# A change to a kernel

A Trainium2 kernel in raw Bass. Each change is traced through the code before it is run; then its result is given, and at the end why.

## The inputs

From the reference program:

~~~python
kernel_name = 'mk_lm_tower_d1_tok_ids1024_r4_c0cdb6'
~~~

The reference program's inputs, by name, type and shape:

~~~text
x: int32 [4, 1024]
L0_tok_coeff_weight: float32 [50257, 4]
L0_tok_base_embed_weight: float32 [4, 256]
L0_tok_lang_bias: float32 [4, 256]
L0_attn_Wv: float32 [256, 256]
L0_attn_bv: float32 [256]
L0_attn_Wo: float32 [256, 256]
L0_attn_bo: float32 [256]
L0_ffn_moe_router: float32 [256, 8]
L0_ffn_moe_w13: float32 [8, 256, 1024]
L0_ffn_moe_w2: float32 [8, 512, 256]
~~~

## The kernel

This version passes the check below. Parts that the changes do not touch are left out, as marked.

~~~python
import math
from contextlib import ExitStack
import concourse.bass as bass
from concourse import mybir
F32 = mybir.dt.float32
BF16 = mybir.dt.bfloat16
F16 = mybir.dt.float16
I32 = mybir.dt.int32
U32 = mybir.dt.uint32
ALU = mybir.AluOpType
ACT = mybir.ActivationFunctionType
X = mybir.AxisListType.X
ds = bass.ds
P = 128
NBATCH, S, D = 4, 1024, 256
# ... lines 16 to 22 left out
E, FF = 8, 512
# ... lines 24 to 31 left out
NJ = D // DK
NR = S // NJ
ETILES = 2 * T // P + E
ECOLS = ETILES + 2
USUAL = ETILES - 4
SAFE = 40.0
XW = D + 2
DE = D + E
# ... lines 40 to 42 left out
XBUF = 4
WIDE, BUFS, RING = 3, 2, 4
EARLY = 3
# ... lines 46 to 50 left out
EPS = 1e-5
# ... lines 52 to 58 left out
        self.room, self.at = room, 0
# ... lines 60 to 74 left out
class Chain:
    def __init__(self, eng, sem):
        self.eng, self.sem, self.n = eng, sem, 0
    def __call__(self, instruction):
        self.n += 1
        instruction.then_inc(self.sem, 1)
        self.eng.wait_ge(self.sem, self.n)
def attention(g, ins, out, sem, tmp, early, late, initial):
# ... lines 83 to 90 left out
    head_i, head_mask, mmask = early("head_i", [P, 2, H], I32), early("head_mask", [P, 2, H]), early("mmask", [P, 2, H, NA])
    mod_i, mod_sel, tri_f = early("mod_i", [P, P], I32), early("mod_sel", [P, P]), early("tri_f", [P, P])
# ... lines 93 to 96 left out
    tmax, csum, tvar, tseed = late("tmax", [P, KT]), late("csum", [P, KT]), late("tvar", [P, KT]), late("tseed", [P, KT], I32)
# ... lines 98 to 116 left out
    qf = tmp("qf", [P, 2, S], BF16)
# ... lines 118 to 121 left out
    acc_s, rden = tmp("acc_s", [P, 512]), tmp("rden", [P, 4, 8])
    z, z_blk = tmp("z", [P, 2, 4, NJ // 2, NB]), tmp("z_blk", [P, 2, 2, P])
    h1s, xn, rows = tmp("h1s", [P, 2, 2, DE]), tmp("xn", [P, 2, D]), tmp("rows", [P, 2, 2, XW], I32)
    rows_h, rows_f = rows[:].bitcast(F16), rows[:].bitcast(F32)
    top, top_i, top_f = tmp("top", [P, 2, 8]), tmp("top_i", [P, 2, 8], U32), tmp("top_f", [P, 2, 2])
    picked, chosen = tmp("picked", [P, 4, E]), tmp("chosen", [P, 2, E], BF16)
    run = tmp("run", [P, 2, 2, E])
    place, prod = tmp("place", [P, 2, E]), tmp("prod", [P, 2, 2 * E])
    pos, pos_i = tmp("pos", [P, 4]), tmp("pos_i", [P, 2, 4], I32)
    stats, var, seed = tmp("stats", [P, 2, 6]), tmp("var_h", [P, 2]), tmp("seed", [P, 2], I32)
    mean, spread, y, t1 = tmp("mean", [P, 2]), tmp("spread", [P, 2]), tmp("y", [P, 2]), tmp("t1_h", [P, 2])
    moments = tmp("moments", [P, 2, 2])
    rstd, gap, even = tmp("rstd_h", [P, 2]), tmp("gap", [P, 2, 2, 2]), tmp("even", [P, 2])
    WB = 3
    count_i, tiles = tmp("count_i", [P, E], I32), tmp("tiles", [P, E])
    first = [tmp(f"first{i}", [P, E]) for i in range(4)]
    ahead, over, row = tmp("ahead", [P, E]), tmp("over", [P, 1]), tmp("row", [P, 1], I32)
    apart, apart_j, apart_i = tmp("apart", [P, NT, E]), tmp("apart_j", [P, NT]), tmp("apart_i", [P, 4], I32)
# ... lines 140 to 146 stand in the diff
    tmp.at = max(tmp.at, EXPERTS_ROOM)
    w_raw = tmp("w_raw", [P, WB, 2 * FF])
    row_hot = acc_s[:].rearrange("p (k r) -> p k r", k=4)
    tile_hot = z_blk[:].rearrange("p g k r -> p (g k r)")[:, 0:4 * ECOLS].rearrange("p (k t) -> p k t", k=4)
    u_mm, u_read, u_step, qf_ready = sem("u_mm"), sem("u_read"), sem("u_step"), sem("qf_ready")
    scores_ready, exp_done, summed = sem("scores_ready"), sem("exp_done"), sem("a_summed")
    acc_copied = sem("acc_copied")
    folded, fold_read, rden_step = sem("folded"), sem("fold_read"), sem("rden_step")
    blk_zeroed, z_turned, z_placed = sem("blk_zeroed"), sem("z_turned"), sem("z_placed")
    heads_ready = sem("heads_ready")
    h_mm, h_copied, chosen_ready = sem("h_mm"), sem("h_copied"), sem("chosen_ready")
    rank_mm, rank_read, pos_ready = sem("rank_mm"), sem("rank_read"), sem("pos_ready")
    gap_ready, gap_done, rows_ready = sem("gap_ready"), sem("gap_done"), sem("rows_ready")
    h_stored, x_stored = [sem("h_stored0"), sem("h_stored1")], [sem("x_stored0"), sem("x_stored1")]
    noted, dve_step = [sem("noted0"), sem("noted1")], sem("p_dve_step")
    w_in, w_hi, w_lo = [sem(f"w_in{k}") for k in range(WB)], sem("w_hi"), sem("w_lo")
    wo_in, blank_in, ex_in = sem("wo_in"), sem("blank_in"), sem("ex_in")
    router_mm, router_copied = sem("router_mm"), sem("router_copied")
# ... lines 165 to 171 stand in the diff
    BC, BCT, PROD, M5T, KMOV, MMASK = range(1, 7)
    ZT, TRI, TOT = 256, 288, 288 + 2 * E
    pieces = []
    for e in range(E):
        for c in range(2):
            pieces.append((w13[e, P * c:P * c + P, :], g.w13_p[:, 0, c, e, :], g.w13_p[:, 1, c, e, :]))
    for e in range(E):
        pieces.append((w2[e].rearrange("(c p) d -> p c d", p=P), g.w2_p[:, 0, :, e, :], g.w2_p[:, 1, :, e, :]))
    PAIRS = {(1, 0): 4, (2, 1): 5, (3, 12): 6, (3, 13): 7}
    LATE = HG
    W13 = 2 * E
    BESIDE = W13 + EARLY
    def raw(n):
        piece = w_raw[:, n % WB, :]
        return piece if n < W13 else piece.rearrange("p (c d) -> p c d", c=4)
    def pieces_of(grp):
        return range(BESIDE * grp // GROUPS, BESIDE * (grp + 1) // GROUPS)
# ... lines 189 to 192 left out
    def preparing(grp, step):
        batch = grp // HG + 1
        return batch if initial and grp % HG == step and batch < NBATCH else None
    def tile_of(grp, kk):
        return KT * (grp // HG) + 2 * (grp % HG) + kk
    def sync(sp):
        out_rows = out[0:T].rearrange("(t p) d -> p t d", p=P)
        x_rows = g.xrows.rearrange("(t p) d -> p t d", p=P)
        def load(n):
            if n >= WB:
                sp.wait_ge(w_lo, n - WB + 1)
            sp.dma_start(raw(n), pieces[n][0]).then_inc(w_in[n % WB], 16)
        def store_h(grp):
            t = tile_of(grp, 0)
            sp.wait_ge(h_copied, 2 * grp + 2)
            sp.dma_start(out_rows[:, t:t + 2], h1s[:, grp % 2, :, 0:D]).then_inc(h_stored[grp % 2], 16)
        def store_x(grp):
            t = tile_of(grp, 0)
            sp.wait_ge(rows_ready, grp + 1)
            sp.dma_start(x_rows[:, t:t + 2], rows[:, grp % 2]).then_inc(x_stored[grp % 2], 16)
# ... lines 213 to 235 left out
        if initial:
            weights_and_keys()
        for grp in range(GROUPS):
            for n in pieces_of(grp):
                load(n)
            if grp == 0:
                if initial:
                    heads_of_batches()
                    sp.wait_ge(consts_ready, 1)
                for n in range(TROWS // P):
                    sp.dma_start(g.table[P * n:P * n + P, :], g.blank[:]).then_inc(blank_in, 16)
            if grp >= 1:
# ... lines 248 to 254 stand in the diff
        store_x(GROUPS - 1)
        if initial:
            sp.wait_ge(heads_in, 16 * (NBATCH - 1))
        for k in range(2):
            sp.wait_ge(h_stored[k], 16 * (GROUPS // 2))
            sp.wait_ge(x_stored[k], 16 * (GROUPS // 2))
    def tensor(pe):
        def query_product(grp, half):
            n, b, hg = 2 * grp + half, grp // HG, grp % HG
            if n >= 1:
                pe.wait_ge(u_read, n)
            if initial and half == 0 and grp == 1:
# ... lines 267 to 270 left out
            if half == 0 and grp >= 2:
                pe.wait_ge(h_copied, 2 * (grp - 2) + 2)
            pe.matmul(PS[:, UB, :], g.krb[:, b % 2, P * hg:P * hg + P],
                      g.xq[:, S * b + 512 * half:S * b + 512 * half + 512], start=True, stop=True).then_inc(u_mm, 1)
        def scores(u):
            if u >= BUFS:
                pe.wait_ge(exp_done, u - BUFS + 1)
            for i, item in enumerate(unit_items(u)):
# ... lines 279 to 284 left out
                last = pe.matmul(PS[:, WIDE * (u % BUFS) + i, :], g.ak[r, k0:k0 + P],
                                 qf[r, grp % 2, 512 * c:512 * c + 512], start=True, stop=True)
            last.then_inc(scores_ready, 1)
        def sums(quad):
            grp, kt, c, _ = place_of(4 * quad)
# ... lines 290 to 299 left out
        def fold(grp):
# ... lines 301 to 314 left out
            for i in range(4):
                last = pe.matmul(PS[:, UB, 64 * i:64 * i + 64], acc_s[:, P * i:P * i + P],
                                 g.fold_sel[:], start=True, stop=True)
            last.then_inc(folded, 1)
        def turn(grp):
            pe.wait_ge(fold_read, grp + 1)
            for kk in range(2):
                last = pe.transpose(PS[0:NR, UB, ZT + P * kk:ZT + P * kk + P],
                                    z[:, grp % 2, 2 * kk:2 * kk + 2].rearrange("p h j n -> p (h j n)"), g.ident[:])
            last.then_inc(z_turned, 1)
        def tile_rows(grp, kk):
            t = tile_of(grp, kk)
# ... lines 327 to 332 left out
            if kk == 0:
                pe.wait_ge(z_placed, grp + 1)
            else:
                pe.wait_ge(h_copied, 2 * grp + 1)
            pe.matmul(PS[:, UB, 0:DE], g.xT[0:XROWS, P * t:P * t + P], g.resid[:], start=True, stop=False)
            pe.matmul(PS[:, UB, 0:DE], z_blk[:, grp % 2, kk, :], g.pair[:, t % KT, :], start=False, stop=True).then_inc(h_mm, 1)
        def last_residuals():
            for kk in range(2):
                t = tile_of(LAST, kk)
                pe.matmul(PS[:, kk, 0:DE], g.xT[0:XROWS, P * t:P * t + P], g.resid[:], start=True, stop=False)
        def last_rows():
            pe.wait_ge(z_placed, LAST + 1)
            for kk in range(2):
                t = tile_of(LAST, kk)
                pe.matmul(PS[:, kk, 0:DE], z_blk[:, LAST % 2, kk, :], g.pair[:, t % KT, :], start=False, stop=True).then_inc(h_mm, 1)
        def slot_table():
            pe.wait_ge(hot_ready, 1)
            for k in range(4):
                pe.matmul(PS[:, 0, 0:ECOLS], row_hot[:, k, :], tile_hot[:, k, :], start=k == 0, stop=False)
            pe.wait_ge(table_copied, 1)
            pe.matmul(PS[:, 0, 0:ECOLS], table_f[:], g.ident[:, 0:ECOLS], start=False, stop=True).then_inc(table_turned, 1)
# ... lines 354 to 455 left out
        def again(n, bank):
            for _ in range(n):
                pe.matmul(PS[:, bank, :], kmov[:, 0, 0:4].rearrange("p h r -> p (h r)"),
                          kmov[:, 1].rearrange("p h r -> p (h r)"), start=True, stop=True)
        def keys_again(n):
            for _ in range(n):
# ... lines 462 to 465 left out
        def after(quad):
# ... lines 467 to 480 left out
            second = f + 4 if grp == LAST else f + 6
# ... lines 482 to 502 left out
            if at == (10 if grp == LAST else 14) and grp >= 1:
# ... lines 504 to 557 left out
        fold(LAST)
        turn(LAST)
        last_rows()
        rank(LAST)
        slot_table()
        pe.wait_ge(near_ready, 1)
        pe.matmul(PS[0:1, 5, 0:1], near_p[:], g.ones[:, 0:1], start=True, stop=True).then_inc(near_mm, 1)
        for n in range(12):
            pe.matmul(PS[:, 0, :], g.ones_b[:], g.ak[:, 0:512], start=True, stop=True)
    def gpsimd(pool):
        def low(n):
            pool.wait_ge(w_hi, n + 1)
            pool.tensor_tensor(pieces[n][2], raw(n), pieces[n][1], ALU.subtract).then_inc(w_lo, 1)
        def note(grp):
            pool.wait_ge(pos_ready, grp + (2 if grp < LATE else 1))
            for k in range(2):
                for kk in range(2):
                    pool.indirect_dma_start(g.slots, bass.IndirectOffsetOnAxis(
# ... lines 576 to 581 stand in the diff
                                        bass.IndirectOffsetOnAxis(g.xi[:, t:t + 1].bitcast(U32), 0)).then_inc(gathered[batch], 16)
        def values(batch):
            pool.wait_ge(xtok_ready, batch + 1)
            for c in range(2):
                last = pool.tensor_copy(g.va[:, KT * batch:KT * batch + KT, c, 8 * c:8 * c + NA], xa)
            last.then_inc(va_ready, 1)
        split = Chain(pool, sem("a_pool_split"))
        def tokens_split(batch):
            slots = ak_one[:, :, 0:NSPLIT * NA].rearrange("p t (s n) -> p t s n", n=NA)
            def twice(src):
                return src.unsqueeze(2).to_broadcast([P, KT, 2, NA])
            pool.wait_ge(ak_mm, batch)
            pool.tensor_copy(slots[:, :, 5], xa)
            split(pool.tensor_copy(slots[:, :, 0:4:3], twice(xa)))
            split(pool.tensor_tensor(a_res[:, 0], xa, slots[:, :, 0], ALU.subtract))
            split(pool.tensor_copy(slots[:, :, 1:5:3], twice(a_res[:, 0])))
            split(pool.tensor_tensor(a_res[:, 1], a_res[:, 0], slots[:, :, 1], ALU.subtract))
# ... lines 599 to 604 left out
        def constants():
            step = Chain(pool, pool_step)
            own_head = g.xT[0:H, 0:S]
            step(pool.memset(g.xT[0:XR0, 0:S], 0.0))
            step(pool.memset(own_head, 1.0))
            step(pool.affine_select(own_head, own_head, [[1, S]], ALU.is_ge, 0.0, 0, -NR))
            pool.affine_select(own_head, own_head, [[-1, S]], ALU.is_ge, 0.0, NR - 1, NR).then_inc(heads_ready, 1)
            step(pool.memset(g.fold_sel[:], 0.0))
            picks = g.fold_sel[:].rearrange("p (c s r) -> p c s r", c=2, s=4)
            step(pool.affine_select(picks, picks, [[-8, 2], [-32, 4], [-1, 8]], ALU.not_equal, 1.0, 0, 1))
            step(pool.affine_select(tri_f[:], g.ones[:], [[1, P]], ALU.is_gt, 0.0, 0, -1))
            step(pool.tensor_copy(g.tri_b[:], tri_f[:]))
            step(pool.memset(g.ones_b[:], 1.0))
            step(pool.iota(g.iota_i[:], [[1, P]], 0, 0))
            step(pool.tensor_copy(g.iota_r[:], g.iota_i[:]))
            step(pool.iota(g.iota_i[:, 0:E], [[S * NBATCH, E]], 0, 0))
            step(pool.tensor_copy(g.expert_base[:], g.iota_i[:, 0:E]))
            step(pool.iota(g.iota_i[:, 0:ECOLS], [[0, ECOLS // 2], [2 * P, 2]], 2 * T, 2))
            step(pool.tensor_copy(g.spare_row[:], g.iota_i[:, 0:ECOLS]))
            step(pool.iota(g.pair_no[:], [[2 * P, NT], [1, 2]], 0, 2))
            step(pool.memset(g.blank[:], 4 * T))
            pool.sem_inc(consts_ready, 1)
# ... lines 627 to 642 left out
        for grp in range(GROUPS):
            if preparing(grp, 2) is not None:
                values(preparing(grp, 2))
                tokens_split(preparing(grp, 2))
            if preparing(grp, 3) is not None:
                queries(preparing(grp, 3))
            if initial and grp == GROUPS - HG:
                pool.wait_ge(krb_ready, NBATCH)
            for noted_grp in range(GROUPS - 2):
                if grp == noted_grp + (3 if noted_grp < LATE else 2):
                    note(noted_grp)
            for n in pieces_of(grp):
                pool.wait_ge(w_in[n % WB], 16 * (n // WB + 1))
# ... lines 656 to 663 stand in the diff
        pool.indirect_dma_start(table_s[:], None, g.table,
                                bass.IndirectOffsetOnAxis(row[:].bitcast(U32), 0),
                                bounds_check=TROWS - 1, oob_is_err=True).then_inc(table_in, 16)
        pool.wait_ge(idx_ready, 1)
# ... lines 668 to 677 stand in the diff
        def gap_exp(grp):
            act.wait_ge(gap_ready, grp + 1)
            act.activation(gap[:, grp % 2, 1, :], gap[:, grp % 2, 0, :], ACT.Exp).then_inc(gap_done, 1)
        def high(n):
            act.wait_ge(w_in[n % WB], 16 * (n // WB + 1))
            act.copy(pieces[n][1], raw(n)).then_inc(w_hi, 1)
        def exponents(batch):
            act.wait_ge(submax, batch + 1)
            act.activation(g.cw[:, KT * batch:KT * batch + KT], g.cw[:, KT * batch:KT * batch + KT], ACT.Exp).then_inc(exped, 1)
        def first_tokens():
            act.wait_ge(dve_out, BC)
            act.activation(g.warm[0:1, 0:1], g.ident[0:1, 0:1], ACT.Exp)
            exponents(0)
# ... lines 691 to 716 left out
            if u in token_units:
                exponents(token_units[u])
        gap_exp(GROUPS - 2)
        act.wait_ge(summed, ITEMS // 4)
        act.wait_ge(w_hi, BESIDE)
        for n in range(BESIDE, BESIDE + WB):
            high(n)
        act.wait_ge(scaled, 1)
        for kk in range(2):
            last = act.activation(xn[:, kk, :], h1s[:, LAST % 2, kk, 0:D], ACT.Identity, bias=mean[:, kk:kk + 1], scale=rstd[:, kk:kk + 1])
        last.then_inc(halved, 1)
        act.wait_ge(halved, 1)
# ... lines 729 to 736 stand in the diff
            n = 2 * grp + half
            dve.wait_ge(u_mm, n + 1)
            dve.tensor_copy(u1[:], PS[:, UB, :]).then_inc(u_step, 1)
            dve.wait_ge(u_step, 2 * n + 1)
            dve.scalar_tensor_tensor(ures[:], u1[:], g.part_c[:, 0:1], PS[:, UB, :], ALU.mult, ALU.add).then_inc(u_read, 1)
        def query_thirds(grp, half):
            n = 2 * grp + half
            dve.wait_ge(u_read, n + 1)
            dve.tensor_copy(u2[:], ures[:]).then_inc(u_step, 1)
            dve.wait_ge(u_step, 2 * n + 2)
            if half == 0 and grp >= 2:
                dve.wait_ge(scores_ready, (GITEMS * (grp - 1) - 1) // WIDE + 1)
            dve.scalar_tensor_tensor(qf[:, grp % 2, 512 * half:512 * half + 512], u2[:], g.part_c[:, 1:2], ures[:],
                                     ALU.mult, ALU.add).then_inc(qf_ready, 1)
# ... lines 751 to 773 left out
        def copy_rows(grp, kk):
            dve.wait_ge(h_mm, 2 * grp + kk + 1)
            if kk == 0 and grp >= 2:
                dve.wait_ge(h_stored[grp % 2], 16 * (grp // 2))
            dve.tensor_copy(h1s[:, grp % 2, kk, :], PS[:, kk if grp == LAST else UB, 0:DE]).then_inc(h_copied, 1)
        def choose(grp):
            logit = h1s[:, grp % 2, :, D:DE]
            dve.wait_ge(h_copied, 2 * grp + 2)
            for kk in range(2):
                last = dve.max(top[:, kk, :], logit[:, kk, :])
            link(last)
            for kk in range(2):
                last = dve.max_index(top_i[:, kk, :], top[:, kk, :], logit[:, kk, :])
# ... lines 787 to 790 left out
            dve.tensor_tensor(chosen[:], picked[:, 0:2, :], picked[:, 2:4, :], ALU.add).then_inc(chosen_ready, 1)
        def normalise(grp):
            h = h1s[:, grp % 2, :, 0:D]
            for kk in range(2):
                last = dve.bn_stats(stats[:, kk, :], h[:, kk, :])
            link(last)
            for kk in range(2):
                last = dve.bn_aggr(moments[:, kk, :], stats[:, kk, :])
            link(last)
            link(dve.tensor_scalar(var[:], moments[:, :, 1], EPS, None, ALU.add))
            link(dve.tensor_scalar(seed[:], var[:].bitcast(I32), 1, None, ALU.logical_shift_right))
            link(dve.tensor_scalar(y[:].bitcast(I32), seed[:], -1.0, 1597463007.0, ALU.mult, ALU.add))
            for scale in (1.0, 0.25, 0.0625):
                link(dve.scalar_tensor_tensor(t1[:], y[:], scale, y[:], ALU.mult, ALU.mult))
                link(dve.tensor_tensor(t1[:], t1[:], var[:], ALU.mult))
                link(dve.scalar_tensor_tensor(y[:], t1[:], -3.0, y[:], ALU.add, ALU.mult))
            dve.tensor_tensor(spread[:], top[:, :, 1], top[:, :, 0], ALU.subtract)
# ... lines 808 to 824 stand in the diff
        def last_slots():
            link(dve.tensor_scalar(at_row_i[:], pos_i[:, LAST % 2, :], P - 1, None, ALU.bitwise_and))
            dve.tensor_copy(at_row[:], at_row_i[:])
            firsts = prod[:].rearrange("p k (t e) -> p (k t) e", e=E)
            link(dve.tensor_tensor(firsts, picked[:], first[3][:].unsqueeze(1).to_broadcast([P, 4, E]), ALU.mult))
            link(dve.reduce_sum(at_tile[:], firsts, X))
            link(dve.tensor_tensor(at_tile[:], at_tile[:], apart_f[:], ALU.add))
            for k in range(4):
                dve.tensor_scalar(row_hot[:, k, :], g.iota_r[:], at_row[:, k:k + 1], None, ALU.is_equal)
                hot = dve.tensor_scalar(tile_hot[:, k, :], g.iota_r[:, 0:ECOLS], at_tile[:, k:k + 1],
                                        late_no[:, k // 2, k % 2:k % 2 + 1], ALU.is_equal, ALU.mult)
            hot.then_inc(hot_ready, 1)
        def rows_cleared():
            t = tile_of(LAST, 0)
            dve.tensor_scalar(late_no[:], g.pair_no[:, t:t + 2, :].rearrange("p t k -> p k t"), float(-4 * T), None, ALU.add)
            dve.memset(first_rows, 0.0).then_inc(zeroed, 1)
        def weigh(grp):
            dve.wait_ge(gap_done, grp + 1)
            w = rows_f[:, grp % 2, :, D:XW]
            link(dve.tensor_scalar(even[:], gap[:, grp % 2, 1, :], 1.0, None, ALU.add))
            link(dve.reciprocal(w[:, :, 0], even[:]))
            dve.scalar_tensor_tensor(w[:, :, 1], gap[:, grp % 2, 1, :], -1.0, w[:, :, 0], ALU.add, ALU.mult).then_inc(rows_ready, 1)
        def rank_read_out(grp):
            now, then = run[:, grp % 2], run[:, (grp + 1) % 2]
            dve.wait_ge(rank_mm, grp + 1)
            link(dve.tensor_tensor(now[:, 1, :], now[:, 0, :], PS[:, UB, TOT:TOT + E], ALU.add))
            dve.tensor_tensor(then[:, 0, :], now[:, 1, :], PS[:, UB, TOT + E:TOT + 2 * E], ALU.add)
            dve.tensor_tensor(place[:].rearrange("p t e -> p (t e)"), PS[:, UB, TRI:TRI + 2 * E],
                              now.rearrange("p t e -> p (t e)"), ALU.add).then_inc(rank_read, 1)
        def places_out(grp):
# ... lines 855 to 863 left out
            dve.tensor_tensor(apart[:, t:t + 2, :], picked[:, 2:4, :], picked[:, 0:2, :], ALU.subtract)
            link(dve.tensor_scalar(apart_i[:], pos_i[:, grp % 2, :], 7, SLOTS - 1, ALU.logical_shift_right, ALU.bitwise_and))
            link(dve.tensor_copy(apart_f[:], apart_i[:]))
            link(dve.tensor_tensor(apart_j[:, t:t + 2], apart_f[:, 2:4], apart_f[:, 0:2], ALU.subtract))
        def tiles_out():
            count = run[:, GROUPS % 2, 0, :]
            dve.wait_ge(rank_read, GROUPS)
            link(dve.tensor_tensor(ahead[:], count, g.expert_base[:], ALU.subtract))
            link(dve.tensor_scalar(count_i[:], ahead[:], float(P - 1), None, ALU.add))
            link(dve.tensor_scalar(count_i[:], count_i[:], 7, None, ALU.logical_shift_right))
            link(dve.tensor_copy(tiles[:], count_i[:]))
            src = tiles
            for i, step in enumerate((1, 2, 4)):
                dve.tensor_copy(first[i][:, 0:step], src[:, 0:step])
                link(dve.tensor_tensor(first[i][:, step:], src[:, step:], src[:, 0:E - step], ALU.add))
                src = first[i]
            link(dve.tensor_tensor(first[3][:], src[:], tiles[:], ALU.subtract))
            dve.tensor_scalar(first[0][:, 0:E - 1], first[3][:, 1:E], g.row_no[:], None, ALU.is_le)
            link(dve.tensor_scalar(tiles[:], tiles[:], float(SLOTS), None, ALU.min))
            link(dve.tensor_scalar(ahead[:, 0:E - 1], tiles[:, 0:E - 1], -1.0, float(SLOTS), ALU.mult, ALU.add))
            link(dve.tensor_tensor(ahead[:, 0:E - 1], ahead[:, 0:E - 1], first[0][:, 0:E - 1], ALU.mult))
            link(dve.reduce_sum(over[:], ahead[:, 0:E - 1], X))
            dve.tensor_tensor(row[:], over[:], g.row_no[:], ALU.add).then_inc(row_ready, 1)
        def experts_of_tiles():
            link(dve.tensor_tensor(te_f[:], g.iota_r[0:1, 0:ECOLS].unsqueeze(1).to_broadcast([1, E - 1, ECOLS]),
                                   first[3][0:1, 1:E].unsqueeze(2).to_broadcast([1, E - 1, ECOLS]), ALU.is_ge))
            link(dve.tensor_reduce(te_sum[:, 1:ECOLS + 1], te_f[:].rearrange("p e t -> p t e"), X, ALU.add))
            dve.tensor_copy(g.tile_expert[:, 0:1], te_sum[:, 1:2])
            dve.tensor_copy(g.tile_expert[:, 1:ECOLS + 1], te_sum[:, 1:ECOLS + 1]).then_inc(flags_ready, 1)
        def flags_out():
            dve.wait_ge(near_mm, 1)
            link(dve.tensor_scalar(flags[:, 0:1], first[2][0:1, E - 1:E], float(USUAL), None, ALU.is_gt))
            link(dve.tensor_tensor(flags[:, 1:2], flags[:, 0:1], PS[0:1, 5, 0:1], ALU.add))
            dve.tensor_scalar(g.more[:], flags[:, 1:2], 1.0, None, ALU.min).then_inc(flags_ready, 1)
        def slots_out():
            dve.wait_ge(table_turned, 1)
            link(dve.tensor_tensor(slot_i[:], PS[:, 0, 0:ECOLS], g.spare_row[:], ALU.min))
            dve.tensor_scalar(g.idx_tok[:], slot_i[:], 1, None, ALU.logical_shift_right).then_inc(idx_ready, 1)
            link(dve.tensor_scalar(second_i[:], slot_i[:], 1, None, ALU.bitwise_and))
            dve.tensor_copy(g.second[:], second_i[:])
        def near_out():
            link(dve.tensor_tensor(apart[:], apart[:], first[3][:].unsqueeze(1).to_broadcast([P, NT, E]), ALU.mult))
            link(dve.reduce_sum(near[:], apart[:], X))
            link(dve.tensor_tensor(near[:], near[:], apart_j[:], ALU.add))
# ... lines 908 to 910 left out
        def tokens_shifted(batch):
# ... lines 912 to 914 left out
            dve.tensor_tensor(cw, cw, tmax[:].unsqueeze(2).to_broadcast([P, KT, NB]), ALU.subtract).then_inc(submax, 1)
        def tokens_varied(batch):
# ... lines 917 to 926 left out
            link(dve.tensor_scalar(tvar[:], tvar[:], 0.0, EPS, ALU.max, ALU.add))
        def tokens_normal(batch):
            link(dve.tensor_scalar(tseed[:], tvar[:].bitcast(I32), 1, None, ALU.logical_shift_right))
            link(dve.tensor_scalar(trstd[:].bitcast(I32), tseed[:], -1.0, 1597463007.0, ALU.mult, ALU.add))
            for scale in (1.0, 0.25, 0.0625):
                link(dve.scalar_tensor_tensor(tt[:], trstd[:], scale, trstd[:], ALU.mult, ALU.mult))
                link(dve.tensor_tensor(tt[:], tt[:], tvar[:], ALU.mult))
                link(dve.scalar_tensor_tensor(trstd[:], tt[:], -3.0, trstd[:], ALU.add, ALU.mult))
# ... lines 935 to 943 left out
        def tokens_split(batch):
# ... lines 945 to 949 left out
            link(dve.tensor_tensor(a_res[:, 0], xa, slots[:, :, 0], ALU.subtract))
            link(dve.tensor_copy(slots[:, :, 1:5:3], twice(a_res[:, 0])))
            link(dve.tensor_tensor(a_res[:, 1], a_res[:, 0], slots[:, :, 1], ALU.subtract))
# ... lines 953 to 973 left out
        def flag_out():
# ... lines 975 to 977 left out
            dve.tensor_scalar(g.flag[:], worst[:, 1:2], -1.0, 1.0, ALU.mult, ALU.add).then_inc(flag_set, 1)
        def weights_and_keys():
# ... lines 980 to 988 left out
            link(dve.tensor_scalar(head_i[:], head_i[:], 4, None, ALU.logical_shift_right))
# ... lines 990 to 992 left out
            link(dve.tensor_tensor(base_s[:], base_s[:], lb_s[:], ALU.add))
            link(dve.tensor_scalar(cst_s[:], cst_s[:], 0.1, None, ALU.mult))
            link(dve.scalar_tensor_tensor(bt, base_s[:], float(D) ** 0.5, cst_s[:], ALU.mult, ALU.add))
            link(dve.reduce_sum(msum[:, 0:1], bt, X))
            link(dve.tensor_scalar(msum[:, 1:2], msum[:, 0:1], -1.0 / D, None, ALU.mult))
            give(dve.tensor_scalar(bc[:], bt, msum[:, 1:2], None, ALU.add))
# ... lines 999 to 1046 left out
            dve.scalar_tensor_tensor(kres[:], k1[:], g.part_c[0:PART, 0:1], PS[0:PART, 6, :], ALU.mult, ALU.add).then_inc(kres_ready, 1)
# ... lines 1048 to 1050 left out
            dve.scalar_tensor_tensor(g.krb[0:PART, 0, :], k2[:], g.part_c[0:PART, 1:2], kres[:], ALU.mult, ALU.add)
# ... lines 1052 to 1063 left out
        def router_out():
            dve.wait_ge(later_in, 64)
            dve.wait_ge(router_mm, 1)
            dve.scalar_tensor_tensor(rc[:], PS[:, UB, 0:E].unsqueeze(1).to_broadcast([P, 2, E]), -1.0 / D, g.rt_s[:],
                                     ALU.mult, ALU.add).then_inc(router_copied, 1)
# ... lines 1069 to 1089 left out
        if initial:
            dve.scalar_tensor_tensor(g.krb[0:PART, 1, :], k2[:], g.part_c[0:PART, 1:2], kres[:], ALU.mult, ALU.add)
            dve.memset(g.resid[:], 0.0)
            pairs_first()
        for grp in range(GROUPS):
# ... lines 1095 to 1106 left out
            if grp >= 2:
                normalise(grp - 2)
            if grp >= 1:
                fold_out(grp - 1)
            if grp >= 2:
                normal_rows(grp - 2)
# ... lines 1113 to 1120 left out
            if grp == LAST:
# ... lines 1122 to 1135 left out
                query_halves(grp + 1, 1)
            if grp >= 1:
                choose(grp - 1)
            if initial and grp == 3:
                pair_after(6)
                pair_after(7)
            if preparing(grp, 1):
                tokens_out(preparing(grp, 1), 0)
            if preparing(grp, 2):
                keys_out(preparing(grp, 2))
            if grp >= 2:
                weigh(grp - 2)
            if grp == LAST:
# ... lines 1149 to 1155 stand in the diff
                flag_out()
            if 1 <= grp < LAST:
# ... lines 1158 to 1183 stand in the diff
    part, rest = tmp("rm_part", [H, 2, 512], BF16), tmp("rm_rest", [H, 2, 512])
    u_s, rmax = tmp("u_s", [P, HG, 4, P]), tmp("rmax", [P, NT, H])
    zeroed, replicated, u_mm, u_copied = sem("rm_zeroed"), sem("rm_replicated"), sem("rm_u_mm"), sem("rm_u_copied")
    tile_in, scored, maxed, negated = sem("rm_tile_in"), sem("rm_scored"), sem("rm_maxed"), sem("rm_negated")
    turned, taken = sem("rm_turned"), sem("rm_taken")
    def sync(sp):
        sp.wait_ge(zeroed, 2)
        for k in range(4):
            sp.dma_start(xTr[32 * k:32 * k + NA, :], g.xT[XR0:XC0, 0:T]).then_inc(replicated, 16)
        sp.wait_ge(replicated, 64)
    def vector(dve):
        dve.sem_inc(u_copied, FREE)
        dve.sem_inc(maxed, FREE)
# ... lines 1197 to 1216 left out
        link = Chain(dve, taken)
# ... lines 1218 to 1220 left out
        for n in range(8):
            dve.wait_ge(turned, n + 1)
            shift = PS[0:H, n, :]
            spread = g.xq[:, S * (n // 2):S * (n // 2) + S].rearrange("p (j r) -> p r j", j=NJ)[:, 32 * (n % 2):32 * (n % 2) + 32, :]
            link(dve.tensor_copy(part[:, 0], shift))
            link(dve.tensor_tensor(rest[:, 0], shift, part[:, 0], ALU.subtract))
            link(dve.tensor_copy(part[:, 1], rest[:, 0]))
            link(dve.tensor_tensor(rest[:, 1], rest[:, 0], part[:, 1], ALU.subtract))
            dve.tensor_copy(spread[32:32 + H], part[:, 0].rearrange("p (r j) -> p r j", j=NJ))
            dve.tensor_copy(spread[64:64 + H], part[:, 1].rearrange("p (r j) -> p r j", j=NJ))
            link(dve.tensor_copy(spread[96:96 + H], rest[:, 1].rearrange("p (r j) -> p r j", j=NJ)))
    def tensor(pe):
        pe.sem_inc(u_mm, FREE)
        pe.sem_inc(scored, FREE)
# ... lines 1235 to 1243 left out
                last.then_inc(u_mm, 1)
                pe.wait_ge(u_copied, t + 1 + FREE)
                for h in range(H):
                    m = 2 + 2 * (h % 2)
                    pe.wait_ge(maxed, t * H + max(h - 1, 0) + FREE)
                    for c in range(2):
                        last = pe.matmul(PS[:, m + c, :], u_s[:, h // 4, h % 4, :],
                                         xTr[:, ds(b * S + c * 512, 512)], start=True, stop=True)
                    last.then_inc(scored, 1)
        pe.wait_ge(negated, 1)
        for n in range(8):
            for i in range(4):
# ... lines 1256 to 1262 stand in the diff
    xs = xs_w[:].bitcast(F16)
    act_s, hid = spare("act_s", [P, FF]), spare("hid", [P, FF])
    halves, hidT = tmp("halves", [P, XBUF, 2, FF], BF16), tmp("hidT", [P, XBUF, 8, P], BF16)
    y_s, weight = tmp("y_s", [P, XBUF, D]), tmp("weight", [P, 2])
    xs_in, hT_in = [sem(f"xs_in{k}") for k in range(XBUF)], [sem(f"hT_in{k}") for k in range(XBUF)]
    y_out = [sem("y_out0"), sem("y_out1")]
    zeroed, up_mm, sp_step = sem("zeroed"), sem("up_mm"), sem("sp_step")
    silu_done, hid_ready, split_step, hid_split = sem("silu_done"), sem("hid_ready"), sem("split_step"), sem("hid_split")
    y_mm, y_copied, y_free = sem("y_mm"), sem("y_copied"), sem("y_free")
    weighed, w_lo, flags_ready = sem("weighed"), sem("w_lo"), sem("flags_ready")
    assert tmp.at <= EXPERTS_ROOM
    xT_in = [sem(f"xT_in{k}") for k in range(XBUF)]
# ... lines 1275 to 1289 left out
    def sync(sp):
        def turn_x(k, round_):
            sp.wait_ge(xs_in[k], 16 * round_ + 16)
            sp.sem_inc(sp_step, 1)
            sp.dma_start_transpose(xsT[:, k], xs[:, k, 0:4 * P]).then_inc(xT_in[k], 16)
        def turn_hidden(k, j):
            sp.wait_ge(hid_split, j + 1)
            sp.sem_inc(sp_step, 1)
            sp.dma_start_transpose(hidT[:, k], halves[:, k].rearrange("p a f -> p (a f)")).then_inc(hT_in[k], 16)
        def body(i, last):
            for k in range(XBUF):
                if not last:
                    turn_hidden(k, i * XBUF + k)
                    turn_x(k, i + 1)
                elif k < XBUF - 1:
# ... lines 1305 to 1310 stand in the diff
            pool.indirect_dma_start(xs_w[:, j % XBUF, :], None, g.xrows,
                                    bass.IndirectOffsetOnAxis(g.idx_tok[:, j:j + 1].bitcast(U32), 0),
                                    bounds_check=T - 1, oob_is_err=False).then_inc(xs_in[j % XBUF], 16)
        pool.sem_inc(y_free, XBUF + 1)
        pool.wait_ge(zeroed, 1)
        for j in range(XBUF):
            gather(j)
        lows_left(pool)
        def scatter(m, apart):
            if m >= 2:
                pool.wait_ge(y_out[m % 2], 16 * (m // 2))
                pool.sem_inc(y_free, 1)
            if m >= 1 and apart == 1:
                pool.wait_ge(y_out[(m - 1) % 2], 16 * ((m - 1) // 2 + 1))
            pool.wait_ge(y_copied, m + 1 + FREE)
            pool.indirect_dma_start(out, bass.IndirectOffsetOnAxis(g.idx_tok[:, m:m + 1].bitcast(U32), 0),
                                    y_s[:, m % XBUF, :], None, bounds_check=T + 2 * P - 1, oob_is_err=True,
                                    compute_op=ALU.add).then_inc(y_out[m % 2], 16)
        def run(tiles, apart):
            for j in range(XBUF, tiles):
# ... lines 1331 to 1336 stand in the diff
                scatter(m, apart)
            for k in range(2):
                pool.wait_ge(y_out[k], 16 * (tiles // 2))
        pool.wait_ge(flags_ready, 2)
        more = pool.value_load(g.more[0:1, 0:1], min_val=0, max_val=1)
        with pool.If(more > 0):
            run(ETILES, 1)
        with pool.If(more < 1):
            run(USUAL, 2)
    def tensor(pe):
        def expert(j):
            col = j + 1
            return pe.value_load(g.tile_expert[0:1, ds(col, 1) if not isinstance(col, int) else slice(col, col + 1)],
# ... lines 1350 to 1389 left out
        pe.wait_ge(w_lo, 2 * E)
# ... lines 1391 to 1394 left out
        pe.wait_ge(w_lo, 3 * E)
        steps(pe, body)
    def scalar(act):
# ... lines 1398 to 1405 left out
        act.sem_inc(y_copied, FREE)
# ... lines 1407 to 1418 left out
    def vector(dve):
        def hidden(k, j, round_):
            pair = xs_w[:, k, D:XW].bitcast(F32)
            dve.wait_ge(xT_in[k], 16 * round_ + 16)
            dve.tensor_scalar(weight[:, k % 2:k % 2 + 1], g.second[:, ds(j, 1) if not isinstance(j, int) else slice(j, j + 1)],
                              pair[:, 1:2], pair[:, 0:1], ALU.mult, ALU.add).then_inc(weighed, 1)
# ... lines 1425 to 1428 left out
        def halved(k, j):
# ... lines 1430 to 1432 left out
            dve.tensor_tensor(halves[:, k, 1], hid[:], halves[:, k, 0], ALU.subtract).then_inc(hid_split, 1)
        def body(i, last):
            for k in range(XBUF):
                hidden(k, i * XBUF + k, i)
                if not last or k < XBUF - 1:
                    halved(k, i * XBUF + k)
                else:
                    dve.wait_ge(hi_ready, 1)
                    dve.tensor_tensor(hidT[:, k, 4:8, :], PS[:, HTB, :].rearrange("p (c r) -> p c r", c=4), hidT[:, k, 0:4, :],
                                      ALU.subtract).then_inc(lo_ready, 1)
        dve.sem_inc(hid_ready, FREE)
        steps(dve, body)
    return sync, gpsimd, vector, scalar, tensor
def tower(nc, ins, out):
    with ExitStack() as whole:
# ... lines 1448 to 1450 left out
        def sem(name):
            if name not in made:
                made[name] = whole.enter_context(nc.semaphore(name))
            return made[name]
        g = Parts()
        g.PS = whole.enter_context(nc.psum_tensor("PS", [P, 8, 512], F32))
        g.xrows = nc.dram_tensor("xrows", (T, XW), I32, kind="Internal").ap()
        g.slots = nc.dram_tensor("slots", (TROWS * P, 1), I32, kind="Internal").ap()
# ... lines 1459 to 1464 left out
        g.iota_i, g.iota_r = held("iota_i", [P, P], I32), held("iota_r", [P, P])
        g.spare_row, g.blank = held("spare_row", [P, ECOLS]), held("blank", [P, P], I32)
        g.pair_no, g.expert_base = held("pair_no", [P, NT, 2], I32), held("expert_base", [P, E])
        g.iota_p = held("iota_p", [P, 1], I32)
        g.part_r, g.part_c, g.row_no = held("part_r", [P, 1]), held("part_c", [P, 2]), held("row_no", [P, 1])
        g.flag, g.more, g.warm = held("flag", [1, 1], I32), held("more", [1, 1], I32), held("warm", [1, 1])
        g.idx_tok, g.second = held("idx_tok", [P, ECOLS], I32), held("second", [P, ECOLS])
        g.tile_expert = held("tile_expert", [1, ECOLS + 1], I32)
# ... lines 1473 to 1485 left out
        g.xi, g.cw, g.vb = held("xi", [P, NT], I32), held("cw", [P, NT, NB]), held("vb", [P, NB * NB])
# ... lines 1487 to 1489 left out
        room = held("room", [P, ROOM])
# ... lines 1491 to 1502 left out
        sp_e, pool_e, dve_e, act_e, pe_e = experts(g, out, sem, Carve(room[:]), lows_a)
# ... lines 1504 to 1506 left out
        sp_f, pool_f, dve_f, act_f, pe_f = experts(g, out, sem_again, Carve(room[:]), lows_b)
# ... lines 1508 to 1521 left out
        with nc.Block() as block:
            @block.sync
            def _(sp):
                again(sp, both(sp_a, sp_e), None, sp_r, both(sp_b, sp_f))
            @block.gpsimd
            def _(pool):
                again(pool, both(pool_a, pool_e), clear, None, both(pool_b, pool_f))
            @block.vector
            def _(dve):
                again(dve, both(dve_a, dve_e), None, dve_r, both(dve_b, dve_f))
            @block.scalar
            def _(act):
                again(act, both(act_a, act_e), None, None, both(act_b, act_f))
            @block.tensor
            def _(pe):
# ... lines 1537 to 1566 left out
~~~

## The check

Each version is built for the chip and then run in the instruction-level simulator with its race detector on. The run must end, and the outputs must be finite and agree with the reference within bounds. A version can fail by a data race, a semaphore race, a deadlock, NaN or inf, wrong values, a read of memory that it has not written, or a refusal by the build. The simulator fills memory that was never written with NaN and refuses most reads of bytes that still belong to an earlier tile.

## Change 1, to the kernel above

~~~diff
--- before.py
+++ after.py
@@ -140,7 +140,7 @@
     apart_f, near, near_p, flags = tmp("apart_f", [P, 4]), tmp("near", [P, NT]), tmp("near_p", [P, 1]), tmp("flags", [1, 2])
     table_s, table_f = tmp("table_s", [P, P], I32), tmp("table_f", [P, P])
     slot_i, second_i = tmp("slot_i", [P, ECOLS], I32), tmp("second_i", [P, ECOLS], I32)
-    te_f = qf[0:1].rearrange("p g q -> p (g q)").bitcast(F32)[:, 0:(E - 1) * ECOLS].rearrange("p (e t) -> p e t", e=E - 1)
+    te_f = acc_s[0:1].bitcast(BF16)[:, 0:(E - 1) * ECOLS].rearrange("p (e t) -> p e t", e=E - 1)
     te_sum = tmp("te_sum", [1, ECOLS + 1])
     late_no, at_tile = tmp("late_no", [P, 2, 2]), tmp("at_tile", [P, 4])
     at_row, at_row_i = tmp("at_row", [P, 4]), tmp("at_row_i", [P, 4], I32)
@@ -165,7 +165,7 @@
     blk_ready, pair_mm, pair_copied = sem("blk_ready"), sem("pair_mm"), sem("pair_copied")
     near_ready, near_mm = sem("near_ready"), sem("near_mm")
     row_ready, table_in, table_copied, table_turned = sem("row_ready"), sem("table_in"), sem("table_copied"), sem("table_turned")
-    scaled, halved, hot_ready = sem("scaled"), sem("halved"), sem("hot_ready")
+    scaled, halved, hot_ready, seeded = sem("scaled"), sem("halved"), sem("hot_ready"), sem("seeded")
     idx_ready, flags_ready, zeroed = sem("idx_ready"), sem("flags_ready"), sem("zeroed")
     ACC, UB = 6, 7
     LAST = GROUPS - 1
@@ -248,7 +248,7 @@
                 store_h(grp - 1)
             if grp >= 2:
                 store_x(grp - 2)
-        for n in range(BESIDE, len(pieces)):
+        for n in range(BESIDE, BESIDE + WB):
             load(n)
         store_x(GROUPS - 2)
         store_h(GROUPS - 1)
@@ -576,6 +576,19 @@
                         pos_i[:, grp % 2, 2 * k + kk:2 * k + kk + 1].bitcast(U32), 0),
                         g.pair_no[:, tile_of(grp, kk), k:k + 1], None,
                         bounds_check=TROWS * P - 1, oob_is_err=True).then_inc(noted[grp % 2], 16)
+        def last_scales():
+            step = Chain(pool, sem("a_pool_scales"))
+            pool.wait_ge(seeded, 1)
+            for _ in range(3):
+                step(pool.tensor_tensor(t1[:], y[:], y[:], ALU.mult))
+                step(pool.tensor_tensor(t1[:], t1[:], var[:], ALU.mult))
+                step(pool.tensor_scalar(t1[:], t1[:], -0.5, 1.5, ALU.mult, ALU.add))
+                step(pool.tensor_tensor(y[:], y[:], t1[:], ALU.mult))
+            step(pool.tensor_tensor(t1[:], moments[:, :, 0], y[:], ALU.mult))
+            pool.tensor_copy(rstd[:], y[:])
+            step(pool.tensor_scalar(mean[:], t1[:], -1.0, None, ALU.mult))
+            pool.sem_inc(scaled, 1)
+            pool.tensor_tensor(gap[:, LAST % 2, 0, :], spread[:], y[:], ALU.mult).then_inc(gap_ready, 1)
         def gather(batch):
             for t in range(KT * batch, KT * batch + KT):
                 pool.indirect_dma_start(g.cw[:, t, :], None, ins["coeff"],
@@ -656,8 +669,7 @@
                 pool.tensor_copy(pieces[n][1], raw(n)).then_inc(w_hi, 1)
                 low(n)
         note(GROUPS - 2)
-        for n in range(BESIDE, BESIDE + WB):
-            low(n)
+        last_scales()
         pool.wait_ge(row_ready, 1)
         for k in range(2):
             pool.wait_ge(noted[k], 64 * ((GROUPS - k) // 2))
@@ -668,10 +680,20 @@
         for k in range(2):
             pool.wait_ge(h_stored[k], 16 * (GROUPS // 2))
             pool.wait_ge(x_stored[k], 16 * (GROUPS // 2))
+    def loads_left(sp):
+        for n in range(BESIDE + WB, len(pieces)):
+            sp.wait_ge(w_lo, n - WB + 1)
+            sp.dma_start(raw(n), pieces[n][0]).then_inc(w_in[n % WB], 16)
     def lows_left(pool):
-        for n in range(BESIDE + WB, len(pieces)):
+        for n in range(BESIDE, BESIDE + WB):
             pool.wait_ge(w_hi, n + 1)
             pool.tensor_tensor(pieces[n][2], raw(n), pieces[n][1], ALU.subtract).then_inc(w_lo, 1)
+    def piece_left(pool, n):
+        pool.wait_ge(w_in[n % WB], 16 * (n // WB + 1))
+        pool.tensor_copy(pieces[n][1], raw(n)).then_inc(w_hi, 1)
+        pool.wait_ge(w_hi, n + 1)
+        pool.tensor_tensor(pieces[n][2], raw(n), pieces[n][1], ALU.subtract).then_inc(w_lo, 1)
+    left = (loads_left, lows_left, [lambda pool, n=n: piece_left(pool, n) for n in range(BESIDE + WB, len(pieces))])
     def scalar(act):
         token_units = {(GITEMS * HG * (batch - 1) + 4 * 12) // WIDE: batch for batch in range(1, NBATCH)} if initial else {}
         gap_units = {(GITEMS * (grp + 2) + 4 * 9) // WIDE: grp for grp in range(GROUPS - 2)}
@@ -729,8 +751,6 @@
         act.copy(rows_h[:, LAST % 2, :, 0:D], xn[:]).then_inc(halved, 1)
         gap_exp(LAST)
         act.activation(g.warm[0:1, 0:1], g.ident[0:1, 0:1], ACT.Silu)
-        for n in range(BESIDE + WB, len(pieces)):
-            high(n)
     def vector(dve):
         link = Chain(dve, dve_step)
         def query_halves(grp, half):
@@ -808,17 +828,31 @@
             link(dve.tensor_scalar(rstd[:], y[:], -0.125, None, ALU.mult))
             dve.tensor_tensor(gap[:, grp % 2, 0, :], spread[:], rstd[:], ALU.mult).then_inc(gap_ready, 1)
             link(dve.scalar_tensor_tensor(mean[:], moments[:, :, 0], -1.0, rstd[:], ALU.mult, ALU.mult))
-            if grp == LAST:
-                dve.sem_inc(scaled, 1)
-        def normal_rows(grp):
+        def normal_values(grp):
             h = h1s[:, grp % 2, :, 0:D]
-            if grp >= 2:
-                dve.wait_ge(x_stored[grp % 2], 16 * (grp // 2))
             for kk in range(2):
                 last = dve.tensor_scalar(xn[:, kk, :], h[:, kk, :], rstd[:, kk:kk + 1], mean[:, kk:kk + 1], ALU.mult, ALU.add)
             link(last)
+        def upper_rows(grp):
+            if grp >= 2:
+                dve.wait_ge(x_stored[grp % 2], 16 * (grp // 2))
             link(dve.tensor_copy(rows_h[:, grp % 2, :, 0:D], xn[:]))
+        def lower_rows(grp):
             dve.tensor_tensor(rows_h[:, grp % 2, :, D:2 * D], xn[:], rows_h[:, grp % 2, :, 0:D], ALU.subtract)
+        def normal_rows(grp):
+            normal_values(grp)
+            upper_rows(grp)
+            lower_rows(grp)
+        def last_stats(kk):
+            link(dve.bn_stats(stats[:, kk, :], h1s[:, LAST % 2, kk, 0:D]))
+        def last_seeds():
+            for kk in range(2):
+                last = dve.bn_aggr(moments[:, kk, :], stats[:, kk, :])
+            link(last)
+            link(dve.tensor_scalar(var[:], moments[:, :, 1], EPS, None, ALU.add))
+            link(dve.tensor_scalar(seed[:], var[:].bitcast(I32), 1, None, ALU.logical_shift_right))
+            dve.tensor_tensor(spread[:], top[:, :, 1], top[:, :, 0], ALU.subtract)
+            dve.tensor_scalar(y[:].bitcast(I32), seed[:], -1.0, 1597463007.0, ALU.mult, ALU.add).then_inc(seeded, 1)
         def last_rows():
             dve.wait_ge(halved, 2)
             dve.tensor_tensor(rows_h[:, LAST % 2, :, D:2 * D], xn[:], rows_h[:, LAST % 2, :, 0:D], ALU.subtract)
@@ -1149,7 +1183,6 @@
                 rank_read_out(grp - 1)
                 places_out(grp - 1)
                 normalise(grp - 1)
-                normal_rows(grp - 1)
             if preparing(grp, 0):
                 tokens_varied(preparing(grp, 0))
             if initial and grp == GROUPS - HG:
@@ -1158,26 +1191,32 @@
                 rank_read_out(grp - 1)
             dve.wait_ge(summed, GQUADS * (grp + 1))
             dve.tensor_scalar(acc_s[:], PS[:, ACC, :], TINY, None, ALU.add).then_inc(acc_copied, 1)
+        normal_values(LAST - 1)
         fold_out(LAST)
+        upper_rows(LAST - 1)
         place_blocks(LAST)
+        lower_rows(LAST - 1)
+        weigh(LAST - 1)
         copy_rows(LAST, 0)
+        dve.wait_ge(h_copied, 2 * LAST + 1)
+        last_stats(0)
         copy_rows(LAST, 1)
         choose(LAST)
-        weigh(LAST - 1)
+        last_stats(1)
+        last_seeds()
         rank_read_out(LAST)
         tiles_out()
-        normalise(LAST)
         places_out(LAST)
-        last_rows()
-        weigh(LAST)
         last_slots()
         dve.wait_ge(table_in, 16)
         dve.tensor_copy(table_f[:], table_s[:]).then_inc(table_copied, 1)
+        last_rows()
+        weigh(LAST)
+        slots_out()
         experts_of_tiles()
-        slots_out()
         near_out()
         flags_out()
-    return sync, gpsimd, lows_left, vector, scalar, tensor
+    return sync, gpsimd, left, vector, scalar, tensor
 def row_maxima(g, sem, tmp):
     PS = g.PS
     xTr, xtile = tmp("xTr", [P, T]), tmp("xtile", [XROWS, 2, P])
@@ -1256,7 +1295,8 @@
                 last = pe.transpose(PS[0:H, n, P * i:P * i + P], rmax[:, 4 * n + i, :], g.ident[:])
             last.then_inc(turned, 1)
     return sync, vector, tensor
-def experts(g, out, sem, tmp, lows_left):
+def experts(g, out, sem, tmp, left):
+    loads_left, lows_left, pieces_left = left
     PS = g.PS
     spare = Carve(g.shared[:, E * 4 * D:])
     xs_w, xsT = tmp("xs", [P, XBUF, XW], I32), tmp("xsT", [P, XBUF, 4, P], F16)
@@ -1305,6 +1345,7 @@
                     turn_hidden(k, i * XBUF + k)
         for k in range(XBUF):
             turn_x(k, 0)
+        loads_left(sp)
         steps(sp, body)
     def gpsimd(pool):
         def gather(j):
@@ -1331,6 +1372,8 @@
                 pool.wait_ge(weighed, j - XBUF + 1)
                 pool.wait_ge(up_mm, j - XBUF + 1)
                 gather(j)
+                if j - XBUF < len(pieces_left):
+                    pieces_left[j - XBUF](pool)
                 if j >= XBUF + 3:
                     scatter(j - XBUF - 3, apart)
             for m in range(tiles - XBUF - 3, tiles):
~~~

### Trace

1. The hunks in order.
- `te_f` moves from `qf` to partition 0 of `acc_s`, as BF16.
- Semaphore `seeded` is added.
- After the group loop, SP loads only pieces BESIDE to BESIDE+WB-1 in attention.
- Pool gains `last_scales` (t1, y, var, moments, rstd, mean, gap, semaphore `a_pool_scales`) and loses three `low` calls.
- `left` bundles `loads_left`, `lows_left` and a list of `piece_left` closures.
- ACT loses its final `high` calls.
- DVE splits `normal_rows`, adds `last_stats` and `last_seeds`, and reorders the tail.
- `experts` calls `loads_left(sp)` after the first `turn_x` calls, and `pieces_left[j - XBUF](pool)` inside `run`.

2. Size and legality of `te_f`. T is 4096, so ETILES = 64 + 8 = 72 and ECOLS = 74. (E-1)*ECOLS = 518 BF16 elements, out of the 1024 in a 512-word row. The values are 0 or 1, exact in BF16. The reduction writes `te_sum`, which takes the same default dtype as the other float temporaries. It fits.

3. `row_hot` is also `acc_s`. Does `te_f` overwrite it while PE reads it? `experts_of_tiles()` now follows `slots_out()`, which begins with `dve.wait_ge(table_turned, 1)`. That increment sits on the fifth matmul, after the four that read `row_hot`. The Trainium skill's TensorE page says matmuls start and end in program order. `fold(LAST)` is earlier still. That wait closes it.

4. Can the experts' room aliasing reach `te_f`? Pool may gather into `xs` after `idx_ready` and the stores. `xs` is 4*258*4 = 4128 bytes and `xsT` is 4096, so both end at 8224 if they are carved from zero. `qf` takes 4096 bytes, and the temporaries between it and `acc_s` (lines 118 to 121) are left out, so the offset of `acc_s` cannot be formed. Leaving `qf` does take the scratch away from a low buffer. This stays a residual risk.

5. Arithmetic of `last_scales`. Each trip gives t1 = y², then t1*var, then 1.5 - 0.5*t1, then y*t1: a Newton step with positive sign. Three trips match the old three steps, whose scales and final -0.125 undo the missing -0.5 factors. Then rstd = y, mean = -moments0*y, gap = spread*y. ACT computes rstd*h + mean. The values agree.

6. Who writes these operands first? `last_seeds` links `bn_aggr`, `var` and `seed`, then issues `spread`, then `y` with `.then_inc(seeded, 1)`. DVE is FIFO, so `spread` precedes `y`. `top` was linked in `choose`. `stats` 0 is written after `dve.wait_ge(h_copied, 2 * LAST + 1)` = 31, and `stats` 1 after `choose` waited for 32. Both are linked. DVE does not rewrite t1, y, var, moments, mean or rstd in the printed lines after `seeded`; lines 855 to 863 are left out.

7. Pool to Pool. The GPSIMD page warns that cores are not ordered between instructions without a wait. Every dependent operation is wrapped in `step`, which waits. `rstd`'s copy has no increment of its own, but each core does its share before its share of the `mean` operation, and that one is waited for before `pool.sem_inc(scaled, 1)`. `values` publishes two copies through the last one in the same form. All operands are SBUF, legal for Pool.

8. `gap_ready` now has two incrementing engines. DVE gives 15 (groups 0 to 14), Pool the sixteenth. Pool's is behind `seeded`, which is behind `normalise(14)` on DVE. `gap_exp(14)`'s wait for 15 cannot be met by Pool's. For gap slot 1, `weigh(13)` waited for `gap_done` 14 before `seeded`, so the overwrite is ordered.

9. The deferred group 14. `normal_values(14)` reads rstd and mean from `normalise(14)`; nothing rewrites them until Pool, after `seeded`. h1s slot 0 is intact, because `copy_rows(15)` writes slot 1. `upper_rows(14)` waits x_stored[0] >= 112 before writing rows slot 0. `weigh(14)` follows `lower_rows(14)`, so `rows_ready` 15 covers all fields. It waits `gap_done` 15, and ACT reaches `gap_exp(14)` right after its units. `xn` is rewritten by ACT only after `scaled`, which follows `lower_rows(14)`.

10. Does ACT's write of rows slot 1 for group 15 pass store_x(13)? No printed x_stored[1] >= 112 wait stands before it. `high(19)` still waits a load that SP issues after that store, but the DMA page says completion is not FIFO per queue, so this does not prove the order. Compared with before, the diff removes no wait on this path; what orders it may be in left-out lines.

11. Cycle in the attention tail? DVE gives `seeded`, then `row_ready`, `hot_ready`. Pool after `note(14)` (pos_ready 15) takes `seeded`, then `row_ready`, then the table gather. DVE then waits `table_in`, later `halved` 2. ACT needs `scaled` and w_in for pieces 19 to 21. Those loads need w_lo up to 19, reached in the group loop. No cycle. PE's warm matmuls on bank 0 follow `near_ready`, which follows `slots_out`'s read.

12. Pieces. There are 24; W13 = 16, BESIDE = 19, so 22 and 23 remain. `loads_left` waits w_lo 20 for 22 and 21 for 23; their slots 1 and 2 held 19 and 20. `lows_left` does 19 to 21 after ACT's w_hi 20 to 22. `piece_left(22)` waits w_in[1] >= 128 and raises w_hi to 23, with all ACT increments already waited for. The default `n=n` binds correctly. Either `If` branch emits both pieces, once executed.

13. Does PE starve? `pe.wait_ge(w_lo, 3 * E)` needs 24. Piece 22 runs at j=4 after weighed >= 1 and up_mm >= 1; piece 23 at j=5 after weighed >= 2 and up_mm >= 2. So PE must issue two up products before that wait, and DVE must finish the first tile's `halved`. Lines 1391 to 1394 between the waits for 16 and 24 are left out. A prologue of two or more tiles works; one of a single tile would hang. The first scatter is at j=7, after both pieces, so `y_copied` does not enter.

14. SP order: the four `turn_x` calls need gathers, which Pool issues before `lows_left`; then the loads. No wait there needs pieces 22 or 23. `flags_ready` still gets 1 from `experts_of_tiles` and 2 from `flags_out`.

15. Weighing. No printed line gives a fault. The riskiest new access is `te_f` over `row_hot`, closed by the `table_turned` wait; the riskiest unseen point is PE's prologue against w_lo 24, where a hang would be the failure. The forecast is a pass.

Verdict before the run: it passes the check (chance of passing: 75 in 100).

### Result

The version passed the check.

## Why change 1 passed

A near version failed with a data race:

~~~text
RaceCondition: Single-core race (core 0)
WRITE(room) without proper synchronization with prior op READ(room) which is DVE instruction #1221, but this WRITE is only synchronized with DVE instructions through #1217. The current op is SDMA packets on HWDGE queue of SP (qSPDynamicHW) engines 0,1,2,3,4,5,6,7,8,9,10,11,12,13,14,15 (#80 on engine 0).
Prior Instruction I-7060 : DVE TensorReduce wait:S[p_dve_step]>=597 out=[dt.float32@room_set+7673:[[11000, 1], [1, 74]]] in=[dt.float32@room_set+1040:[[11000, 1], [1, 74], [74, 7]]] op=AluOpType.add axis=AxisListType.X  update:S[p_dve_step]++1
[cut]
~~~

From that version to this one:

~~~diff
--- before.py
+++ after.py
@@ -141,5 +141,5 @@
     table_s, table_f = tmp("table_s", [P, P], I32), tmp("table_f", [P, P])
     slot_i, second_i = tmp("slot_i", [P, ECOLS], I32), tmp("second_i", [P, ECOLS], I32)
-    te_f = qf[0:1].rearrange("p g q -> p (g q)").bitcast(F32)[:, 0:(E - 1) * ECOLS].rearrange("p (e t) -> p e t", e=E - 1)
+    te_f = acc_s[0:1].bitcast(BF16)[:, 0:(E - 1) * ECOLS].rearrange("p (e t) -> p e t", e=E - 1)
     te_sum = tmp("te_sum", [1, ECOLS + 1])
     late_no, at_tile = tmp("late_no", [P, 2, 2]), tmp("at_tile", [P, 4])
~~~

The fragile place is the order of `experts_of_tiles()` and `slots_out()`. `slots_out` raises `idx_ready`, which releases Pool's gathers into `xs`, and SP then transposes into `xsT`. Before the change the expert reduction came ahead of that increment; now it comes after.

The near version kept `te_f` in `qf`. Its message puts the reduction's input at float 1040 of `room`, 74 * 7 = 518 floats, ending at 1558. If the experts' carve starts at 0, `xs` takes 1032 floats and `xsT` the next 1024, to 2056. The write is an SDMA write from SP's queue, ordered only through DVE #1217, while the read is #1221. The message does not name the destination; it is likely the transpose in `turn_x`.

`te_f = acc_s[0:1].bitcast(BF16)...` moves the scratch. `qf` ends at 1040 + 1024 = 2064, and `acc_s` is carved later, so under a rising carve it starts above 2056. Its own earlier reader, PE's `row_hot` matmuls, is closed by `dve.wait_ge(table_turned, 1)` in `slots_out`.

The deciding rule comes from the code and the message: a semaphore orders only the work before its increment, so later scratch must avoid buffers which that increment frees, unless their next writer also waits for that later work.

The trace in hindsight. The forecast was right. Step 3 decided half of it: the `table_turned` wait orders `row_hot` before `te_f`. Step 4 formed the right end of `xsT`, 8224 bytes, and saw that leaving `qf` matters, but it did not note that `idx_ready` now precedes the reduction. It left the place of `acc_s` open, although a lower bound follows from carving after `qf`. One step draws a wrong conclusion: step 10 says that `high(19)`'s wait does not prove the order. The Trainium skill's DMA page says that when a later descriptor of one queue completes on an engine, an earlier one has finished reading. The store and the load both span 128 partitions and so use all 16 engines, and overwriting `rows` needs only the store's reads to be over. The other steps hold. Steps 4, 6, 10 and 13 rested partly on left-out lines. The pass settles for the simulator that `acc_s` is safe there, that group 15's row write is ordered after the earlier store, and that PE's prologue does not hang on `w_lo` at 24. On a chip these are not run.

To carry over. When a computation is moved past the increment that lets the next phase reuse a shared room, compare the byte range of its scratch with the first buffers that phase fills, and check who last read the new scratch.
